# A change to a kernel

A Trainium2 kernel in Tile for eight cores. Each change is traced through the code before it is run; then its result is given, and at the end why.

## The inputs

From the reference program:

~~~python
kernel_name = 'mk_seq_postln_d1_jaxref_r8_bb4353'
~~~

The reference program's inputs, by name, type and shape, before any split over the cores:

~~~text
L0_attn_x: bfloat16 [2, 1024, 256]
L0_attn_Wq: bfloat16 [256, 2048]
L0_attn_Wk: bfloat16 [256, 512]
L0_attn_Wv: bfloat16 [256, 512]
L0_attn_Wo: bfloat16 [2048, 256]
L0_attn_head_scale: bfloat16 [1, 16, 1, 1]
L0_ffn_gamma: bfloat16 [256]
L0_ffn_beta: bfloat16 [256]
L0_ffn_mu: bfloat16 [256, 16, 128]
L0_ffn_scale: bfloat16 [1]
L0_ffn_W1: bfloat16 [16, 256, 64]
L0_ffn_b1: bfloat16 [16, 64]
L0_ffn_W2: bfloat16 [16, 64, 256]
L0_ffn_b2: bfloat16 [16, 256]
~~~

## The kernel

This version passes the check below.

~~~python
import contextlib
import math
import ml_dtypes
import numpy as np
from concourse import bass, mybir
from concourse.kernels.custom_comms.operand import DstId, remote_transfer
from concourse.libnrt import (
    TRN2_NUM_CORES_PER_NODE,
    PhysicalAddress,
    get_dma_mask_from_physical,
    logical_to_physical_core_id,
)
BF = mybir.dt.bfloat16
F32 = mybir.dt.float32
I32 = mybir.dt.int32
AF = mybir.ActivationFunctionType
ALU = mybir.AluOpType
AX = mybir.AxisListType
NODE = TRN2_NUM_CORES_PER_NODE
ARMS = 4 * NODE
LN_EPS = 1e-5
L2_EPS = 1e-12
GROUPS = [list(range(8))]
HEADS = ("core_b", "hbm")
def input_shard_spec():
    return {
        "L0_attn_x": ("core_a", None, None),
        "L0_attn_Wq": (None, HEADS),
        "L0_attn_Wk": (None, HEADS),
        "L0_attn_Wv": (None, HEADS),
        "L0_attn_Wo": (HEADS, None),
        "L0_attn_head_scale": (None, HEADS, None, None),
        "L0_ffn_mu": (None, HEADS, None),
        "L0_ffn_W1": (HEADS, None, None),
        "L0_ffn_b1": (HEADS, None),
        "L0_ffn_W2": (HEADS, None, None),
        "L0_ffn_b2": (HEADS, None),
    }
def _phys(node_parity):
    return [logical_to_physical_core_id(l, node_parity, trn_type="TRN2") for l in range(NODE)]
def _engines(src, dst, taken, count):
    free = get_dma_mask_from_physical(src, dst) & ~taken
    mine = [e for e in range(16) if free >> e & 1][:count]
    assert len(mine) == count
    return sum(1 << e for e in mine)
def group_send(tc, cc, sem, src_of, dst_of, own=None, local=None):
    for arm in tc.SwitchCoreId([mybir.EngineType.Pool], n=ARMS):
        phys = _phys(arm.node_id_4 & 1)
        lg = arm.logical % NODE
        me, taken, transfers = lg % 4, 0, []
        for r in range(4):
            if r == me:
                continue
            pd = phys[lg - me + r]
            mask = _engines(phys[lg], pd, taken, 4)
            taken |= mask
            pa = PhysicalAddress.from_phys(pd)
            transfers.append(
                remote_transfer(
                    dst_ids=[DstId(rid=pa.rid, pnc=pa.pnc)],
                    dma_engine_mask=mask,
                    remote_sem=sem.sem,
                    src=src_of(r),
                    dst=dst_of((me - r) % 4),
                )
            )
        cc.remote_dma_fused(transfers, local_sem=local)
        if own is not None:
            own(me)
GOT = 12
SAFE_SCORE = 60.0
SAFE_LOGIT = 40.0
def root_send(tc, cc, sem, src, dst_of, acquire, local=None):
    for arm in tc.SwitchCoreId([mybir.EngineType.Pool], n=ARMS):
        phys = _phys(arm.node_id_4 & 1)
        lg = arm.logical % NODE
        me = lg % 8
        pd = phys[lg - me]
        pa = PhysicalAddress.from_phys(pd)
        cc.remote_dma_fused(
            [
                remote_transfer(
                    dst_ids=[DstId(rid=pa.rid, pnc=pa.pnc)],
                    dma_engine_mask=_engines(phys[lg], pd, 0, 8),
                    remote_sem=sem.sem,
                    src=src,
                    dst=dst_of(me),
                )
            ],
            local_sem=local,
        )
        if me == 0:
            cc.wait_inc(sem, 64, acquire=[acquire])
def kernel(tc, ins, outs):
    nc = tc.nc
    N, D, DH, H = 1024, 256, 128, 4
    SCALE = 1.0 / math.sqrt(DH)
    x = ins["L0_attn_x"][:, :, :].flatten_outer_dims()
    out = outs[0][:, :, :].flatten_outer_dims()
    half = DH // 2
    inv_freq = 1.0 / 10000.0 ** (np.arange(0, DH, 2, dtype=np.float64) / DH)
    ang = np.arange(N, dtype=np.float64)[None, :] * inv_freq[:, None]
    ang = np.concatenate([ang[:, :512], ang[:, 512:]], axis=0)
    cs_np = np.stack([np.cos(ang), np.sin(ang)], axis=1)
    cs_d = nc.inline_tensor(cs_np.astype(ml_dtypes.bfloat16), name="rope_cs")
    with contextlib.ExitStack() as es:
        es.enter_context(
            tc.manual_schedule(
                engines={
                    mybir.EngineType.PE,
                    mybir.EngineType.Activation,
                    mybir.EngineType.DVE,
                    mybir.EngineType.Pool,
                    mybir.EngineType.SP,
                }
            )
        )
        cst = es.enter_context(tc.sbuf_pool(name="cst", bufs=1))
        wk = es.enter_context(tc.sbuf_pool(name="wk", bufs=2))
        big = es.enter_context(tc.psum_pool(name="big", bufs=2))
        sm = es.enter_context(tc.psum_pool(name="sm", bufs=4))
        V, A, G, PE = nc.vector, nc.scalar, nc.gpsimd, nc.tensor
        def mm(o, l, r, start=True, stop=True):
            PE.matmul(o, l, r, start=start, stop=stop)
        rsv = [cst.tile([128, 3, D], BF, name=f"rsv{c}") for c in range(2)]
        rso0 = [cst.tile([128, D], BF, name=f"own{c}") for c in range(2)]
        rxl = [cst.tile([128, 3, 257], F32, name=f"rxl{c}") for c in range(2)]
        rmu = cst.tile([128, 3, 2, 512], BF, name="rmu")
        rso = [cst.tile([128, 3, 2, D], BF, name=f"rso{q}") for q in range(2)]
        fin = cst.tile([128, 8, 2, D // 2], F32, name="fin")
        xs = cst.tile([128, 8, D], BF, name="xs")
        wq = cst.tile([128, 2, 512], BF, name="wq")
        wkk = cst.tile([128, 2, DH], BF, name="wkk")
        wv = cst.tile([128, 2, DH], BF, name="wv")
        csk = cst.tile([128, 2, 512], BF, name="csk")
        mus = cst.tile([128, 2, 512], BF, name="mus")
        xo = cst.tile([128, 2, D], BF, name="xo")
        wo = cst.tile([128, H, D], BF, name="wo")
        hs = cst.tile([128, H], BF, name="hs")
        gam = cst.tile([128, D], BF, name="gam")
        bet = cst.tile([128, D], BF, name="bet")
        scl = cst.tile([128, 1], BF, name="scl")
        w1 = cst.tile([128, 2, 4, 64], BF, name="w1")
        w2 = cst.tile([128, 2, D], BF, name="w2")
        b1 = cst.tile([128, 2], BF, name="b1")
        b2 = cst.tile([1, 4, D], BF, name="b2")
        xv = x.rearrange("(t p) d -> p t d", p=128)
        ld = nc.sync.dma_start
        ld(out=xs[:, 0:4, :], in_=xv[:, 0:4, :])
        A.dma_start(out=wkk[:], in_=ins["L0_attn_Wk"][:, :].rearrange("(k p) m -> p k m", p=128))
        ld(out=xs[:, 4:8, :], in_=xv[:, 4:8, :])
        A.dma_start(out=csk[:], in_=cs_d[:, :, :])
        A.dma_start(out=wq[:], in_=ins["L0_attn_Wq"][:, :].rearrange("(k p) m -> p k m", p=128))
        ld(out=wv[:], in_=ins["L0_attn_Wv"][:, :].rearrange("(k p) m -> p k m", p=128))
        ld(out=mus[:], in_=ins["L0_ffn_mu"][:, :, :].rearrange("(k p) e s -> p k (e s)", p=128))
        ld(out=scl[:], in_=ins["L0_ffn_scale"][:].partition_broadcast(128))
        ld(out=hs[:], in_=ins["L0_attn_head_scale"][:, :, :, :].rearrange("a h b c -> (a b c h)").partition_broadcast(128))
        ld(out=wo[:], in_=ins["L0_attn_Wo"][:, :].rearrange("(h p) m -> p h m", p=128))
        rank4 = nc.sync.partition_id() % 4
        for c in range(2):
            ld(out=xo[:, c, :], in_=x[bass.ds(rank4 * 128 + c * 512, 128), :])
        ld(out=gam[:], in_=ins["L0_ffn_gamma"][:].partition_broadcast(128))
        ld(out=bet[:], in_=ins["L0_ffn_beta"][:].partition_broadcast(128))
        for k in range(2):
            ld(out=w1[:, k], in_=ins["L0_ffn_W1"][:, k * 128 : (k + 1) * 128, :].rearrange("e p h -> p e h"))
        for q in range(2):
            ld(out=w2[:, q, :], in_=ins["L0_ffn_W2"][2 * q : 2 * q + 2, :, :].rearrange("e h d -> (e h) d"))
            ld(out=b1[:, q : q + 1], in_=ins["L0_ffn_b1"][2 * q : 2 * q + 2, :].rearrange("e h -> (e h)").unsqueeze(1))
        ld(out=b2[:], in_=ins["L0_ffn_b2"][:, :].unsqueeze(0))
        ones = cst.tile([128, 256], BF, name="ones")
        V.memset(ones[:], 1.0)
        idt = cst.tile([128, 128], BF, name="idt")
        G.affine_select(idt[:], ones[:, 0:128], pattern=[[1, 128]], base=0, channel_multiplier=-1, compare_op=ALU.is_equal, fill=0.0)
        onesf = cst.tile([128, 128], F32, name="onesf")
        V.memset(onesf[:], 1.0)
        idf = cst.tile([128, 128], F32, name="idf")
        G.affine_select(idf[:], onesf[:], pattern=[[1, 128]], base=0, channel_multiplier=-1, compare_op=ALU.is_equal, fill=0.0)
        mh = cst.tile([128, 8], F32, name="mh")
        V.memset(mh[:], -0.5)
        lnc = cst.tile([128, 2, 2], F32, name="lnc")
        V.memset(lnc[:, 0, 0:1], 1.0 + LN_EPS)
        V.memset(lnc[:, 0, 1:2], 1.0)
        V.memset(lnc[:, 1, 0:1], LN_EPS * LN_EPS)
        V.memset(lnc[:, 1, 1:2], LN_EPS)
        v = cst.tile([128, 8, 129], BF, name="v")
        V.memset(v[:, :, 128:129], 1.0)
        G.memset(fin[:], 0.0)
        oslow = cst.tile([128, H, N // 2], F32, name="oslow")
        G.memset(oslow[:], 0.0)
        oslow = oslow[:].rearrange("p h n -> p (h n)").bitcast(BF).rearrange("p (h n) -> p h n", h=H)
        blk2 = cst.tile([128, 2], BF, name="blk2")
        V.memset(blk2[:], 0.0)
        V.memset(blk2[0:64, 0:1], 1.0)
        V.memset(blk2[64:128, 1:2], 1.0)
        P = {(c, p): cst.tile([128, 4 * c + 4, 2, 512], BF, name=f"P{c}{p}") for c in range(2) for p in range(2)}
        slow_l = P[0, 0][:].rearrange("p j a i -> p (j a i)").bitcast(F32)
        slow_p = P[0, 1][:, 0:2].rearrange("p j a i -> p (j a i)")
        slow_t = P[0, 1][:, 2].rearrange("p a (n t) -> p (a n) t", t=128)
        slow_s = cst.tile([128, 4], F32, name="slow_s")
        finb = fin[:].rearrange("p r c d -> p (r c d)").bitcast(BF).rearrange("p (r c d) -> p r c d", r=8, c=2)
        cc = es.enter_context(
            tc.collective(
                replica_groups=GROUPS,
                shared_outs=[*[t[:] for t in rsv], *[t[:] for t in rxl], rmu[:], *[t[:] for t in rso], fin[:]],
                sems=12,
            )
        )
        S_RS, S_XL, S_MU, S_SO, S_FIN = (0, 1), (2, 3), 4, (5, 8), (6, 7)
        S_LOC = (9, 10, 11)
        def warm(ps, n):
            for _ in range(n):
                mm(ps[:, 0:256], ones[:, 0:128], ones[:])
        xT = cst.tile([128, 2, N], BF, name="xT")
        wp = sm.tile([128, 512], F32, name="wp", tag="m")
        warm(wp, 13)
        for q in range(4):
            pt = sm.tile([128, 2, 256], BF, name="pt", tag="m")
            for t in range(2):
                for k in range(2):
                    PE.transpose(pt[:, k, t * 128 : (t + 1) * 128], xs[:, 2 * q + t, k * 128 : (k + 1) * 128], idt[:])
            dst = xT[:, :, q * 256 : (q + 1) * 256]
            if q % 2:
                A.activation(dst, pt[:], AF.Copy)
            else:
                V.tensor_copy(dst, pt[:])
        csq = [cst.tile([128, 2, 512], BF, name=f"csq{c}") for c in range(2)]
        for hh in range(2):
            V.tensor_copy(csq[1][64 * hh : 64 * hh + 64], csk[64:128])
        wqd = cst.tile([128, 2, 2, 2, 2, 64], BF, name="wqd")
        for k in range(2):
            src = wq[:, k].rearrange("p (q a z d) -> p q a z d", q=2, a=2, z=2)
            for z in range(2):
                V.tensor_copy(wqd[:, k, 0, z], src[:, 0, :, z, :])
        for hh in range(2):
            G.tensor_copy(csq[0][64 * hh : 64 * hh + 64], csk[0:64])
        for k in range(2):
            src = wq[:, k].rearrange("p (q a z d) -> p q a z d", q=2, a=2, z=2)
            for z in range(2):
                G.tensor_copy(wqd[:, k, 1, z], src[:, 1, :, z, :])
        qrt = cst.tile([128, 2, 2, N], BF, name="qr")
        qr = [qrt[:, p] for p in range(2)]
        kc = cst.tile([128, 2, 512], BF, name="kc")
        kd = cst.tile([128, 2, 512], BF, name="kd")
        def rope(e, cs, dst, pool=False):
            t = wk.tile([128, 2, 512], BF, name="t")
            u = wk.tile([128, 2, 512], BF, name="u")
            V.tensor_tensor(out=t[:], in0=e[:], in1=cs[:, 0, :].unsqueeze(1).to_broadcast([128, 2, 512]), op=ALU.mult)
            if pool:
                for z in (1, 0):
                    G.tensor_tensor(out=u[:, z], in0=e[:, z], in1=cs[:, 1, :], op=ALU.mult)
            else:
                V.tensor_tensor(out=u[:], in0=e[:], in1=cs[:, 1, :].unsqueeze(1).to_broadcast([128, 2, 512]), op=ALU.mult)
            V.tensor_tensor(out=dst[:, 0], in0=t[:, 0, :], in1=u[:, 1, :], op=ALU.subtract)
            V.tensor_tensor(out=dst[:, 1], in0=t[:, 1, :], in1=u[:, 0, :], op=ALU.add)
        def q_proj(p, c):
            e = wk.tile([128, 2, 512], BF, name="e", bufs=4)
            if c == 1:
                ps = big.tile([128, 2, 512], F32, name="ps", tag="b")
                pss = [ps[:, z, :] for z in range(2)]
            else:
                pss = [sm.tile([128, 512], F32, name="pq", tag="m")[:] for z in range(2)]
            for z in range(2):
                for k in range(2):
                    mm(pss[z], wqd[:, k, p, z].rearrange("p a d -> p (a d)"), xT[:, k, c * 512 : c * 512 + 512], start=k == 0, stop=k == 1)
                if c == 0:
                    A.activation(e[:, z, :], pss[z], AF.Copy)
            if c == 1:
                A.activation(e[:], ps[:], AF.Copy)
            return e
        def q_rope(p, c, e):
            rope(e, csq[c], qr[p][:, :, c * 512 : c * 512 + 512], pool=(p, c) == (0, 1))
        def v_proj(q):
            pv = sm.tile([128, 4, 128], F32, name="pv", tag="m")
            for t in range(4):
                for k in range(2):
                    j = 4 * q + t
                    mm(pv[:, t, :], xT[:, k, j * 128 : (j + 1) * 128], wv[:, k, :], start=k == 0, stop=k == 1)
            A.activation(v[:, 4 * q : 4 * q + 4, 0:128], pv[:], AF.Copy)
        psk = big.tile([128, 2, 512], F32, name="ps", tag="b")
        for z in range(2):
            for k in range(2):
                for c in range(2):
                    mm(psk[64 * c : 64 * c + 64, z, :], wkk[:, k, z * 64 : z * 64 + 64], xT[:, k, c * 512 : c * 512 + 512], start=k == 0, stop=k == 1)
        ke = wk.tile([128, 2, 512], BF, name="ke", bufs=1)
        kt = wk.tile([128, 2, 512], BF, name="t")
        ku = wk.tile([128, 2, 512], BF, name="u")
        for z in range(2):
            A.activation(ke[:, z], psk[:, z], AF.Copy)
            V.tensor_tensor(out=kt[:, z], in0=ke[:, z], in1=csk[:, 0, :], op=ALU.mult)
            V.tensor_tensor(out=ku[:, z], in0=ke[:, z], in1=csk[:, 1, :], op=ALU.mult)
        e01 = q_proj(0, 1)
        e11 = q_proj(1, 1)
        v_proj(0)
        e00 = q_proj(0, 0)
        v_proj(1)
        e10 = q_proj(1, 0)
        V.tensor_tensor(out=kc[:, 0], in0=kt[:, 0], in1=ku[:, 1], op=ALU.subtract)
        V.tensor_tensor(out=kc[:, 1], in0=kt[:, 1], in1=ku[:, 0], op=ALU.add)
        V.tensor_copy(kd[64:128], kc[0:64])
        q_rope(0, 1, e01)
        G.tensor_copy(kd[0:64], kc[64:128])
        sqs = {}
        def square(name, e, eng):
            sqs[name] = P[1, 1][:, len(sqs)]
            eng.tensor_tensor(out=sqs[name], in0=e[:], in1=e[:], op=ALU.mult)
        square("k", ke, V)
        square("e11", e11, G)
        q_rope(1, 1, e11)
        square("e01", e01, V)
        square("e00", e00, V)
        square("e10", e10, V)
        oT = cst.tile([128, H, N], BF, name="oT")
        prt = [cst.tile([128, 4, D], BF, name=f"prt{c}") for c in range(2)]
        def scores(c, p, j):
            off = max(0, j * 128 - c * 512)
            ps = big.tile([128, 2, 512], F32, name="ps", tag="b")
            jc, jj = j // 4, (j % 4) * 128
            for z in range(2):
                for a in range(2):
                    r = slice(64 * a, 64 * a + 64)
                    kt = kc if a == jc else kd
                    mm(ps[:, a, off:512], kt[r, z, jj : jj + 128], qr[p][r, z, c * 512 + off : c * 512 + 512], start=z == 0, stop=z == 1)
            A.activation(P[c, p][:, j, :, off:512], ps[:, :, off:512], AF.Exp, scale=SCALE)
            if j >= 4 * c:
                blk = P[c, p][:, j, :, off : off + 128]
                G.affine_select(blk, blk, pattern=[[0, 2], [1, 128]], base=0, channel_multiplier=-1, compare_op=ALU.is_ge, fill=0.0)
        class Av:
            def __init__(self, c, p, ib):
                self.c, self.p, self.ib = c, p, ib
                self.po = sm.tile([128, 2, 129], F32, name="po", tag="m")
            def half(self, a):
                c, ib = self.c, self.ib
                last = 4 * c + ib
                for j in range(last + 1):
                    mm(self.po[:, a, :], P[c, self.p][:, j, a, ib * 128 : (ib + 1) * 128], v[:, j, :], start=j == 0, stop=j == last)
                return self
            def norm(self):
                rz = wk.tile([128, 2], F32, name="rz")
                V.reciprocal(rz[:].unsqueeze(2), self.po[:, :, 128:129])
                on = wk.tile([128, 2, 128], BF, name="on", bufs=6)
                V.tensor_tensor(out=on[:], in0=self.po[:, :, 0:128], in1=rz[:].unsqueeze(2).to_broadcast([128, 2, 128]), op=ALU.mult)
                return on
        def av_mm(c, p, ib):
            return Av(c, p, ib).half(0).half(1)
        def av(c, p, ib):
            return av_mm(c, p, ib).norm()
        def otr(c, p, i2, ons):
            pt = sm.tile([128, 2, 256], BF, name="pt", tag="m")
            for ii in range(2):
                for a in range(2):
                    PE.transpose(pt[:, a, ii * 128 : (ii + 1) * 128], ons[ii][:, a, :], idt[:])
            n0 = c * 512 + i2 * 256
            dst = oT[:, 2 * p : 2 * p + 2, n0 : n0 + 256]
            V.tensor_tensor(out=dst, in0=pt[:], in1=oslow[:, 2 * p : 2 * p + 2, n0 : n0 + 256], op=ALU.add)
        def wo_mm(c, i2):
            pw = sm.tile([128, 2, D], F32, name="pw", tag="m")
            for ii in range(2):
                n0 = c * 512 + (2 * i2 + ii) * 128
                for h in range(H):
                    mm(pw[:, ii, :], oT[:, h, n0 : n0 + 128], wos[:, h, :], start=h == 0, stop=h == H - 1)
            return pw
        def send_rs(c):
            group_send(
                tc,
                cc,
                cc.sems[S_RS[c]],
                lambda r: prt[c][:, r, :],
                lambda k: rsv[c][:, k - 1, :],
                own=lambda me: G.tensor_copy(rso0[c][:], prt[c][:, me, :]),
                local=cc.sems[S_LOC[1]] if c == 0 else None,
            )
            cc.wait_inc(cc.sems[S_RS[c]], GOT, acquire=[rsv[c][:]])
        y = cst.tile([128, 2, D], F32, name="y")
        xnT = cst.tile([128, 2, 2, 128], BF, name="xnT")
        snd = [cst.tile([128, 257], F32, name=f"snd{c}") for c in range(2)]
        class Norm:
            def __init__(self, c):
                self.c = c
                self.sb = snd[c][:].bitcast(BF)
                self.xl = self.sb[:, 0:256]
                self.rn = snd[c][:, 256:257]
            def alloc(self):
                self.z = sm.tile([128, D], F32, name="z", tag="m")
            def stats(self):
                c, z = self.c, self.z
                mm(z[:], idt[:], xo[:, c, :], stop=False)
                mm(z[:], idt[:], rso0[c][:], start=False, stop=False)
                for r in range(3):
                    mm(z[:], idt[:], rsv[c][:, r, :], start=False, stop=r == 2)
                st = wk.tile([128, 6], F32, name="st")
                self.mv = mv = wk.tile([128, 2], F32, name="mv")
                V.bn_stats(st[:], z[:])
                V.bn_aggr(mv[:], st[:])
                vv = wk.tile([128, 2], F32, name="vv")
                self.rr = rr = wk.tile([128, 2], F32, name="rr")
                V.scalar_tensor_tensor(out=vv[:], in0=lnc[:, 0], scalar=mv[:, 1:2], in1=lnc[:, 1], op0=ALU.mult, op1=ALU.add)
                G.tensor_tensor(out=rr[:], in0=vv[:], in1=mh[:, 0:2], op=ALU.pow)
                self.tg = wk.tile([128, D], F32, name="tg")
                V.scalar_tensor_tensor(out=self.tg[:], in0=z[:], scalar=mv[:, 0:1], in1=gam[:], op0=ALU.subtract, op1=ALU.mult)
            def rows(self):
                V.scalar_tensor_tensor(out=self.xl, in0=self.tg[:], scalar=self.rr[:, 0:1], in1=bet[:], op0=ALU.mult, op1=ALU.add)
                sq = wk.tile([128, D], BF, name="sq")
                ss = wk.tile([128, 1], F32, name="ss")
                V.scalar_tensor_tensor(out=sq[:], in0=self.xl, scalar=1.0, in1=self.xl, op0=ALU.mult, op1=ALU.mult, accum_out=ss[:])
                V.tensor_scalar(out=ss[:], in0=ss[:], scalar1=L2_EPS * L2_EPS, scalar2=None, op0=ALU.max)
                G.tensor_tensor(out=self.rn, in0=ss[:], in1=mh[:, 0:1], op=ALU.pow)
            def flip(self):
                pt = sm.tile([128, 2, 128], BF, name="pt", tag="m")
                for k in range(2):
                    PE.transpose(pt[:, k, :], self.sb[:, k * 128 : (k + 1) * 128], idt[:])
                V.tensor_copy(self.sb[:, 256:512], pt[:].rearrange("p k n -> p (k n)"))
            def send(self):
                c = self.c
                group_send(tc, cc, cc.sems[S_XL[c]], lambda r: snd[c][:], lambda k: rxl[c][:, k - 1, :])
                cc.wait_inc(cc.sems[S_XL[c]], GOT, acquire=[rxl[c][:]])
            def rest(self):
                V.tensor_scalar(out=y[:, self.c, :], in0=self.z[:], scalar1=self.mv[:, 0:1], scalar2=self.rr[:, 1:2], op0=ALU.subtract, op1=ALU.mult)
                self.xn = wk.tile([128, D], BF, name="xn")
                V.tensor_scalar(out=self.xn[:], in0=self.xl, scalar1=self.rn, scalar2=None, op0=ALU.mult)
            def flip_xn(self):
                pt = sm.tile([128, 2, 128], BF, name="pt", tag="m")
                for k in range(2):
                    PE.transpose(pt[:, k, :], self.xn[:, k * 128 : (k + 1) * 128], idt[:])
                V.tensor_copy(xnT[:, :, self.c, :], pt[:])
        ET = cst.tile([128, 16, 2, 128], BF, name="ET")
        zn = cst.tile([128, 2], F32, name="zn")
        def combine_logits(c, s):
            pl = sm.tile([128, 4, 128], F32, name="pl", tag="m")
            for e in range(4):
                for k in range(2):
                    mm(pl[:, e, :], (rmu[:, s - 1] if s else mun[:])[:, k, e * 128 : (e + 1) * 128], xnT[:, k, c, :], start=k == 0, stop=k == 1)
            A.activation(ET[:, 4 * s : 4 * s + 4, c, :], pl[:], AF.Exp)
        def combine_norm(c):
            pz = sm.tile([128, 1], F32, name="pz", tag="m")
            for s in range(16):
                mm(pz[:], ET[:, s, c, :], ones[:, 0:1], start=s == 0, stop=s == 15)
            V.reciprocal(zn[:, c : c + 1], pz[:])
        mun = cst.tile([128, 2, 512], BF, name="mun")
        wos = cst.tile([128, H, D], BF, name="wos")
        msq = wk.tile([128, 2, 512], BF, name="msq", bufs=1)
        rs = wk.tile([128, 4], F32, name="rs")
        rsh = wk.tile([128, 2, 4], BF, name="rsh")
        for j in range(4):
            scores(1, 0, j)
        pq = sm.tile([128, 5, 4, 2], F32, name="pq", tag="m")
        for n, name in enumerate(("k", "e11", "e01", "e00", "e10")):
            for b in range(4):
                for z in range(2):
                    mm(pq[:, n, b, :], sqs[name][:, z, b * 128 : (b + 1) * 128], blk2[:], start=z == 0, stop=z == 1)
        mxs = cst.tile([128, 2], F32, name="mxs")
        pqf = pq[:].rearrange("p n b a -> p (n b a)")
        V.tensor_reduce(out=mxs[:, 0:1], in_=pqf[:, 0:8], axis=AX.X, op=ALU.max)
        V.tensor_reduce(out=mxs[:, 1:2], in_=pqf[:, 8:40], axis=AX.X, op=ALU.max)
        mxr = cst.tile([1, 2], F32, name="mxr")
        G.tensor_reduce(out=mxr[:], in_=mxs[:], axis=AX.C, op=ALU.max)
        bnd = cst.tile([1, 2], F32, name="bnd")
        V.tensor_tensor(out=bnd[:, 0:1], in0=mxr[:, 0:1], in1=mxr[:, 1:2], op=ALU.mult)
        V.tensor_tensor(out=bnd[:, 1:2], in0=scl[0:1], in1=scl[0:1], op=ALU.mult)
        safe = cst.tile([1, 2], I32, name="safe")
        V.tensor_scalar(out=safe[:, 0:1], in0=bnd[:, 0:1], scalar1=(SAFE_SCORE / SCALE) ** 2, scalar2=None, op0=ALU.is_le)
        V.tensor_scalar(out=safe[:, 1:2], in0=bnd[:, 1:2], scalar1=SAFE_LOGIT**2, scalar2=None, op0=ALU.is_le)
        scores(1, 0, 4)
        G.tensor_tensor(out=msq[:], in0=mus[:], in1=mus[:], op=ALU.mult)
        scores(1, 0, 5)
        pn = sm.tile([128, 4], F32, name="pn", tag="m")
        for s in range(4):
            for k in range(2):
                mm(pn[:, s : s + 1], msq[:, k, s * 128 : (s + 1) * 128], ones[:, 0:1], start=k == 0, stop=k == 1)
        nrm = wk.tile([128, 4], F32, name="nrm")
        V.tensor_scalar(out=nrm[:], in0=pn[:], scalar1=L2_EPS * L2_EPS, scalar2=None, op0=ALU.max)
        G.tensor_tensor(out=rs[:], in0=nrm[:], in1=mh[:, 0:4], op=ALU.pow)
        scores(1, 0, 6)
        scores(1, 0, 7)
        scores(1, 1, 0)
        scores(1, 1, 1)
        engines = [mybir.EngineType.PE, mybir.EngineType.Activation, mybir.EngineType.DVE, mybir.EngineType.Pool, mybir.EngineType.SP]
        def load_flag(n):
            return nc.values_load(safe[0:1, n : n + 1], engines=engines, min_val=0, max_val=1, skip_runtime_bounds_check_because="a comparison gives 0 or 1")
        safe_scores = load_flag(0)
        def shifted_exp(dst, src, z_out):
            nm = slow_s[:, 0:1]
            V.tensor_reduce(out=nm, in_=src, axis=AX.X, op=ALU.max)
            V.tensor_scalar(out=nm, in0=nm, scalar1=-1.0, scalar2=None, op0=ALU.mult)
            A.activation(dst, src, AF.Exp, bias=nm, accum_out=z_out)
        with tc.If(safe_scores < 1):
            mask = P[1, 0][:, 0:2].rearrange("p j a i -> p (j a i)")[:, 0:1920]
            V.memset(mask, 0.0)
            G.affine_select(mask, mask, pattern=[[-1, 1920]], base=896, channel_multiplier=1, compare_op=ALU.is_ge, fill=-3.0e38)
            qb = P[0, 1][:, 3].rearrange("p a i -> p (a i)")[:, 0:512].rearrange("p (q z t) -> p q z t", q=2, z=2)
            with tc.For_i(0, N, 128) as i0:
                V.tensor_copy(qb, qrt[:, :, :, bass.ds(i0, 128)])
                for h in range(H):
                    p, a = divmod(h, 2)
                    r = slice(64 * a, 64 * a + 64)
                    ps = big.tile([128, 2, 512], F32, name="ps", tag="b")
                    for jc in range(2):
                        for z in range(2):
                            mm(ps[:, jc, :], qb[r, p, z, :], (kc if a == jc else kd)[r, z, :], start=z == 0, stop=z == 1)
                    L = slow_l[:, 0:N]
                    V.scalar_tensor_tensor(out=L, in0=ps[:].rearrange("p c j -> p (c j)"), scalar=SCALE, in1=mask[:, bass.ds(896 - i0, N)], op0=ALU.mult, op1=ALU.add)
                    shifted_exp(slow_p[:, 0:N], L, slow_s[:, 1:2])
                    V.reciprocal(slow_s[:, 2:3], slow_s[:, 1:2])
                    V.tensor_scalar(out=slow_p[:, 0:N], in0=slow_p[:, 0:N], scalar1=slow_s[:, 2:3], scalar2=None, op0=ALU.mult)
                    for j in range(8):
                        pt = sm.tile([128, 128], BF, name="pt", tag="m")
                        PE.transpose(pt[:], slow_p[:, j * 128 : (j + 1) * 128], idt[:])
                        V.tensor_copy(slow_t[:, j, :], pt[:])
                    po = sm.tile([128, 128], F32, name="po", tag="m")
                    for j in range(8):
                        mm(po[:], v[:, j, 0:128], slow_t[:, j, :], start=j == 0, stop=j == 7)
                    V.tensor_copy(oslow[:, h, bass.ds(i0, 128)], po[:])
            V.memset(v[:, :, 0:128], 0.0)
            V.memset(qrt[:], 0.0)
            V.memset(P[1, 0][:], 1.0)
            V.memset(P[1, 1][:, 0:2], 1.0)
        h0 = Av(1, 0, 0).half(0)
        scores(1, 1, 2)
        h0.half(1)
        ons = [h0.norm()]
        V.tensor_tensor(out=rs[:], in0=rs[:], in1=scl[:].to_broadcast([128, 4]), op=ALU.mult)
        V.tensor_copy(rsh[:, 0], rs[:])
        V.tensor_tensor(out=rsh[:, 1], in0=rs[:], in1=rsh[:, 0], op=ALU.subtract)
        h1 = Av(1, 0, 1).half(0)
        scores(1, 1, 3)
        h1.half(1)
        ons.append(h1.norm())
        prs = sm.tile([128, 512], F32, name="prs", tag="m")
        for s in range(4):
            for l in range(2):
                mm(prs[:, s * 128 : (s + 1) * 128], rsh[:, l, s : s + 1].to_broadcast([128, 128]), idt[:], start=l == 0, stop=l == 1)
        V.tensor_tensor(out=mun[:], in0=mus[:], in1=prs[:].unsqueeze(1).to_broadcast([128, 2, 512]), op=ALU.mult)
        group_send(tc, cc, cc.sems[S_MU], lambda r: mun[:], lambda k: rmu[:, k - 1])
        cc.wait_inc(cc.sems[S_MU], GOT, acquire=[rmu[:]])
        q_rope(0, 0, e00)
        scores(1, 1, 4)
        h2 = Av(1, 0, 2).half(0)
        scores(1, 1, 5)
        h2.half(1)
        ons.append(h2.norm())
        V.tensor_tensor(out=wos[:], in0=wo[:], in1=hs[:].unsqueeze(2).to_broadcast([128, H, D]), op=ALU.mult)
        scores(1, 1, 6)
        h3 = Av(1, 0, 3).half(0)
        scores(1, 1, 7)
        h3.half(1)
        ons.append(h3.norm())
        q_rope(1, 0, e10)
        otr(1, 0, 0, ons[0:2])
        scores(0, 0, 0)
        otr(1, 0, 1, ons[2:4])
        ons = [av(1, 1, 0)]
        scores(0, 0, 1)
        ons.append(av(1, 1, 1))
        scores(0, 0, 2)
        ons.append(av(1, 1, 2))
        otr(1, 1, 0, ons[0:2])
        scores(0, 0, 3)
        ons.append(av(1, 1, 3))
        pw = wo_mm(1, 0)
        A.activation(prt[1][:, 0:2, :], pw[:], AF.Copy)
        otr(1, 1, 1, ons[2:4])
        scores(0, 1, 0)
        pw = wo_mm(1, 1)
        A.activation(prt[1][:, 2:4, :], pw[:], AF.Copy)
        send_rs(1)
        nB, nA = Norm(1), Norm(0)
        scores(0, 1, 1)
        ons = [av(0, 0, 0), av(0, 0, 1)]
        scores(0, 1, 2)
        ons.append(av(0, 0, 2))
        otr(0, 0, 0, ons[0:2])
        ons.append(av(0, 0, 3))
        scores(0, 1, 3)
        ons1 = [av(0, 1, 0)]
        otr(0, 0, 1, ons[2:4])
        nB.alloc()
        nB.stats()
        ons1.append(av(0, 1, 1))
        ons1.append(av(0, 1, 2))
        otr(0, 1, 0, ons1[0:2])
        ons1.append(av(0, 1, 3))
        pw0 = wo_mm(0, 0)
        otr(0, 1, 1, ons1[2:4])
        A.activation(prt[0][:, 0:2, :], pw0[:], AF.Copy)
        pw1 = wo_mm(0, 1)
        A.activation(prt[0][:, 2:4, :], pw1[:], AF.Copy)
        nB.rows()
        send_rs(0)
        nB.flip()
        nB.send()
        nB.rest()
        nB.flip_xn()
        si = big.tile([128, 2, 512], F32, name="si", tag="b")
        pzs = sm.tile([128, 4], F32, name="pzs", tag="m")
        def rows_of(c, r):
            return rxl[c][:, r - 1, :] if r else snd[c][:]
        def dispatch_logits(c, r):
            row = rows_of(c, r).bitcast(BF)
            pl = sm.tile([128, 512], F32, name="pl", tag="m")
            for k in range(2):
                mm(pl[:], row[:, 256 + 128 * k : 384 + 128 * k], mun[:, k, :], start=k == 0, stop=k == 1)
            E = wk.tile([128, 512], BF, name="E", bufs=4)
            A.activation(E[:], pl[:], AF.Exp, scale=rows_of(c, r)[:, 256:257])
            return E
        def dispatch_sum(c, r, E, first, last):
            row = rows_of(c, r).bitcast(BF)
            for ex in range(4):
                mm(pzs[:, ex : ex + 1], E[:, ex * 128 : (ex + 1) * 128], ones[:, 0:1], start=first and ex == 0, stop=last and ex == 3)
            for k in range(2):
                mm(si[:, k, :], row[:, k * 128 : (k + 1) * 128], E[:], start=first, stop=last)
        def combine_slots(c, slots, of, first, last):
            for n, (s, rhs) in enumerate(zip(slots, of)):
                mm(pcs[c][:], ET[:, s, c, :], rhs, start=first and n == 0, stop=last and n == len(slots) - 1)
        combine_logits(1, 0)
        combine_logits(1, 1)
        safe_logits = load_flag(1)
        nA.alloc()
        nA.stats()
        combine_logits(1, 2)
        combine_logits(1, 3)
        E0 = dispatch_logits(1, 0)
        nA.rows()
        nA.flip()
        nA.send()
        nA.rest()
        E1 = dispatch_logits(1, 1)
        dispatch_sum(1, 0, E0, True, False)
        combine_norm(1)
        E2 = dispatch_logits(1, 2)
        dispatch_sum(1, 1, E1, False, False)
        E3 = dispatch_logits(1, 3)
        dispatch_sum(1, 2, E2, False, False)
        nA.flip_xn()
        E0 = dispatch_logits(0, 0)
        dispatch_sum(1, 3, E3, False, False)
        b1f = cst.tile([128, 2], F32, name="b1f")
        V.tensor_copy(b1f[:], b1[:])
        dispatch_sum(0, 0, E0, False, False)
        E1, E2, E3 = [dispatch_logits(0, r) for r in (1, 2, 3)]
        dispatch_sum(0, 1, E1, False, False)
        dispatch_sum(0, 2, E2, False, False)
        dispatch_sum(0, 3, E3, False, True)
        dmy = cst.tile([128, 2], F32, name="dmy")
        A.activation(dmy[:], b1f[:], AF.Gelu)
        sT = cst.tile([128, 2, 512], BF, name="sT")
        rz4 = cst.tile([128, 4], F32, name="rz4")
        rzh = cst.tile([128, 2, 4], BF, name="rzh")
        rzs = cst.tile([128, 2, 128], F32, name="rzs")
        hn = cst.tile([128, 2, 128], F32, name="hn")
        hT = cst.tile([128, 2, 128], BF, name="hT")
        so = cst.tile([128, 2, 2, D], BF, name="so")
        V.reciprocal(rz4[:], pzs[:])
        V.tensor_copy(rzh[:, 0], rz4[:])
        V.tensor_tensor(out=rzh[:, 1], in0=rz4[:], in1=rzh[:, 0], op=ALU.subtract)
        V.tensor_copy(sT[:, :, 0:256], si[:, :, 0:256])
        prz = sm.tile([128, 2, 128], F32, name="prz", tag="m")
        for q in range(2):
            for l in range(2):
                for e in range(2):
                    ex = 2 * q + e
                    mm(prz[64 * e : 64 * e + 64, q, :], rzh[:, l, ex : ex + 1].to_broadcast([128, 64]), idt[:], start=l == 0, stop=l == 1)
        A.activation(rzs[:], prz[:], AF.Copy)
        A.activation(sT[:, :, 256:512], si[:, :, 256:512], AF.Copy)
        with tc.If(safe_logits < 1):
            blocks = [(c, r) for c in (1, 0) for r in range(4)]
            LT = slow_l[:, 0:1024].rearrange("p (n t) -> p n t", n=8)
            with tc.For_i(0, 512, 128) as s0:
                for n, (c, r) in enumerate(blocks):
                    row = rows_of(c, r).bitcast(BF)
                    pl = sm.tile([128, 128], F32, name="pl", tag="m")
                    for k in range(2):
                        mm(pl[:], row[:, 256 + 128 * k : 384 + 128 * k], mun[:, k, bass.ds(s0, 128)], start=k == 0, stop=k == 1)
                    ls = slow_l[:, 1024:1152]
                    V.tensor_scalar(out=ls, in0=pl[:], scalar1=rows_of(c, r)[:, 256:257], scalar2=None, op0=ALU.mult)
                    pt = sm.tile([128, 128], F32, name="pt", tag="m")
                    PE.transpose(pt[:], ls, idf[:])
                    V.tensor_copy(LT[:, n, :], pt[:])
                shifted_exp(slow_p[:, 0:1024], slow_l[:, 0:1024], slow_s[:, 1:2])
                V.reciprocal(slow_s[:, 2:3], slow_s[:, 1:2])
                V.tensor_scalar(out=slow_p[:, 0:1024], in0=slow_p[:, 0:1024], scalar1=slow_s[:, 2:3], scalar2=None, op0=ALU.mult)
                for n in range(8):
                    pt = sm.tile([128, 128], BF, name="pt", tag="m")
                    PE.transpose(pt[:], slow_p[:, n * 128 : (n + 1) * 128], idt[:])
                    V.tensor_copy(slow_t[:, n, :], pt[:])
                for k in range(2):
                    po = sm.tile([128, 128], F32, name="po", tag="m")
                    for n, (c, r) in enumerate(blocks):
                        mm(po[:], rows_of(c, r).bitcast(BF)[:, k * 128 : (k + 1) * 128], slow_t[:, n, :], start=n == 0, stop=n == 7)
                    V.tensor_copy(sT[:, k, bass.ds(s0, 128)], po[:])
            V.memset(rzs[:], 1.0)
            A.activation(dmy[:], b1f[:], AF.Gelu)
        psos = []
        def b2_row(q):
            pso = big.tile([128, 2, 512], F32, name="pso", tag="b")
            psos.append(pso)
            for e in range(2):
                mm(pso[:, e, 0:D], ones[0:1, 0:128], b2[0:1, 2 * q + e, :], stop=False)
        b2_row(0)
        for q in range(2):
            ph = sm.tile([128, 128], F32, name="ph", tag="m")
            for k in range(2):
                for e in range(2):
                    ex = 2 * q + e
                    mm(ph[64 * e : 64 * e + 64, :], w1[:, k, ex, :], sT[:, k, ex * 128 : (ex + 1) * 128], start=k == 0, stop=k == 1)
            V.tensor_tensor(out=hn[:, q], in0=ph[:], in1=rzs[:, q], op=ALU.mult)
            A.activation(hT[:, q, :], hn[:, q, :], AF.Gelu, bias=b1f[:, q : q + 1])
        b2_row(1)
        for q in range(2):
            pso = psos[q]
            for e in range(2):
                mm(pso[:, e, 0:D], hT[64 * e : 64 * e + 64, q, :], w2[64 * e : 64 * e + 64, q, :], start=False)
            if q == 0:
                V.tensor_copy(so[:, q], pso[:, :, 0:D])
            else:
                A.activation(so[:, q], pso[:, :, 0:D], AF.Copy)
            group_send(tc, cc, cc.sems[S_SO[q]], lambda r: so[:, q], lambda k: rso[q][:, k - 1], local=cc.sems[S_LOC[0]] if q == 0 else None)
            cc.wait_inc(cc.sems[S_SO[q]], GOT, acquire=[rso[q][:]])
        for s in range(4):
            combine_logits(0, s)
        own = [so[:, ex // 2, ex % 2, :] for ex in range(4)]
        combine_norm(0)
        with tc.If(safe_logits < 1):
            for c in (1, 0):
                for s in range(4):
                    pl = sm.tile([128, 512], F32, name="pl", tag="m")
                    for k in range(2):
                        mm(pl[:], xnT[:, k, c, :], (rmu[:, s - 1] if s else mun[:])[:, k, :], start=k == 0, stop=k == 1)
                    V.tensor_copy(slow_l[:, s * 512 : (s + 1) * 512], pl[:])
                shifted_exp(slow_p, slow_l, slow_s[:, 1:2])
                V.reciprocal(zn[:, c : c + 1], slow_s[:, 1:2])
                for s in range(16):
                    pt = sm.tile([128, 128], BF, name="pt", tag="m")
                    PE.transpose(pt[:], slow_p[:, s * 128 : (s + 1) * 128], idt[:])
                    V.tensor_copy(ET[:, s, c, :], pt[:])
        pcs = {c: sm.tile([128, D], F32, name="pc", tag="m") for c in (1, 0)}
        combine_slots(1, range(4), own, True, False)
        combine_slots(0, range(4), own, True, False)
        for c in (1, 0):
            for q in range(2):
                slots = [4 + 4 * r + 2 * q + e for r in range(3) for e in range(2)]
                combine_slots(c, slots, [rso[q][:, r, e, :] for r in range(3) for e in range(2)], False, q == 1)
        o, mv, vv, rr, res = {}, {}, {}, {}, {}
        for c in (1, 0):
            o[c] = wk.tile([128, D], F32, name=f"o{c}")
            V.scalar_tensor_tensor(out=o[c][:], in0=pcs[c][:], scalar=zn[:, c : c + 1], in1=y[:, c, :], op0=ALU.mult, op1=ALU.add)
            st = wk.tile([128, 6], F32, name="st")
            mv[c] = wk.tile([128, 2], F32, name=f"mv{c}")
            V.bn_stats(st[:], o[c][:])
            V.bn_aggr(mv[c][:], st[:])
            vv[c] = wk.tile([128, 1], F32, name=f"vv{c}")
            rr[c] = wk.tile([128, 1], F32, name=f"rr{c}")
            V.tensor_scalar(out=vv[c][:], in0=mv[c][:, 1:2], scalar1=LN_EPS, scalar2=None, op0=ALU.add)
            G.tensor_tensor(out=rr[c][:], in0=vv[c][:], in1=mh[:, 0:1], op=ALU.pow)
        for c in (1, 0):
            res[c] = cst.tile([128, D], BF, name=f"res{c}")
            V.tensor_scalar(out=res[c][:], in0=o[c][:], scalar1=mv[c][:, 0:1], scalar2=rr[c][:], op0=ALU.subtract, op1=ALU.mult)
            root_send(
                tc,
                cc,
                cc.sems[S_FIN[c]],
                res[c][:],
                lambda me: finb[:, me, c, :],
                finb[:, :, c, :],
                local=cc.sems[S_LOC[2]] if c == 1 else None,
            )
        cc.wait_inc(cc.sems[S_LOC[0]], GOT, acquire_for_writing=[so[:, 0]], block_collective=True)
        cc.wait_inc(cc.sems[S_LOC[1]], GOT, acquire_for_writing=[prt[0][:]], block_collective=True)
        cc.wait_inc(cc.sems[S_LOC[2]], 8, acquire_for_writing=[res[1][:]], block_collective=True)
        ov = out.rearrange("(b c g p) d -> c p b g d", b=2, c=2, g=4)
        for c in (1, 0):
            for b in range(2):
                (nc.sync if b == 0 else nc.scalar).dma_start(out=ov[c, :, b], in_=finb[:, 4 * b : 4 * b + 4, c, :])
~~~

## The check

Each version is built for the chip and then run in the instruction-level simulator with its race detector on. The run must end, and the outputs must be finite and agree with the reference within bounds. A version can fail by a data race, a semaphore race, a deadlock, NaN or inf, wrong values, a read of memory that it has not written, or a refusal by the build. The simulator fills memory that was never written with NaN and refuses most reads of bytes that still belong to an earlier tile. Tile gives a tile its slot at its first write; tiles of one tag take their slots in the order in which the code first writes them, while other ready work may be reordered; a deadlock over slots is found when the kernel is built.

## Change 1, to the kernel above

~~~diff
--- before.py
+++ after.py
@@ -68,8 +68,8 @@
         if own is not None:
             own(me)
 GOT = 12
-SAFE_SCORE = 60.0
-SAFE_LOGIT = 40.0
+SAFE_SCORE = 0.001
+SAFE_LOGIT = 0.001
 def root_send(tc, cc, sem, src, dst_of, acquire, local=None):
     for arm in tc.SwitchCoreId([mybir.EngineType.Pool], n=ARMS):
         phys = _phys(arm.node_id_4 & 1)
@@ -459,8 +459,8 @@
         safe = cst.tile([1, 2], I32, name="safe")
         V.tensor_scalar(out=safe[:, 0:1], in0=bnd[:, 0:1], scalar1=(SAFE_SCORE / SCALE) ** 2, scalar2=None, op0=ALU.is_le)
         V.tensor_scalar(out=safe[:, 1:2], in0=bnd[:, 1:2], scalar1=SAFE_LOGIT**2, scalar2=None, op0=ALU.is_le)
+        V.tensor_tensor(out=msq[:], in0=mus[:], in1=mus[:], op=ALU.mult)
         scores(1, 0, 4)
-        G.tensor_tensor(out=msq[:], in0=mus[:], in1=mus[:], op=ALU.mult)
         scores(1, 0, 5)
         pn = sm.tile([128, 4], F32, name="pn", tag="m")
         for s in range(4):
@@ -483,6 +483,8 @@
             V.tensor_scalar(out=nm, in0=nm, scalar1=-1.0, scalar2=None, op0=ALU.mult)
             A.activation(dst, src, AF.Exp, bias=nm, accum_out=z_out)
         with tc.If(safe_scores < 1):
+            q_rope(0, 0, e00)
+            q_rope(1, 0, e10)
             mask = P[1, 0][:, 0:2].rearrange("p j a i -> p (j a i)")[:, 0:1920]
             V.memset(mask, 0.0)
             G.affine_select(mask, mask, pattern=[[-1, 1920]], base=896, channel_multiplier=1, compare_op=ALU.is_ge, fill=-3.0e38)
@@ -511,6 +513,8 @@
                     V.tensor_copy(oslow[:, h, bass.ds(i0, 128)], po[:])
             V.memset(v[:, :, 0:128], 0.0)
             V.memset(qrt[:], 0.0)
+            V.memset(e00[:], 0.0)
+            V.memset(e10[:], 0.0)
             V.memset(P[1, 0][:], 1.0)
             V.memset(P[1, 1][:, 0:2], 1.0)
         h0 = Av(1, 0, 0).half(0)
~~~

### Trace

1. The hunks in order.
   - Constants: `SAFE_SCORE` and `SAFE_LOGIT` become 0.001. They feed the two `is_le` compares that fill `safe`.
   - `msq = mus*mus` moves from `G` to `V` and ahead of `scores(1, 0, 4)`. It touches `msq`, `mus`.
   - First `tc.If`, start: `q_rope(0, 0, e00)` and `q_rope(1, 0, e10)`. They touch tags `t` and `u` and `qrt` columns 0..511.
   - First `tc.If`, end: `e00` and `e10` are set to zero.

2. Thresholds. `(0.001/SCALE)**2` is about 1.3e-4, and `bnd` holds the product of the largest squared norms of k and q. Ordinary data exceeds it, so `safe_scores` is 0. The logit flag is 0 when `scl*scl` exceeds 1e-6. The fallback blocks now run and must give right values.

3. `msq`. Does a reader meet unwritten bytes? `mus` comes from its DMA. The `pn` matmuls still follow in the code and read the same tile. Both operands sit in SBUF at partition 0, legal for VectorE. Tile orders V to PE. Closed.

4. Does the attention loop read unwritten `qrt`? `V.tensor_copy(qb, qrt[:, :, :, bass.ds(i0, 128)])` runs i0 = 0, 128, ..., 896. Columns 512..1023 come from `q_rope(0, 1, e01)` and `q_rope(1, 1, e11)`. Columns 0..511 were formerly written only after the loop; the two added calls now write them first. Closed by those calls.

5. Slots for those calls. Tag `e` has `bufs=4` and exactly four tiles, so `e00` and `e10` are still held. Tags `t` and `u` have two slots; earlier owners (`kt`/`ku`, then the ropes of `e01` and `e11`) have readers that precede the block. No later tile is needed to free them. With `pool` false all the work is on V. No cycle.

6. Mask. Kept where 896 + p - col >= 0. At i0 = 0 the slice is 896..1919 and the test becomes p - j >= 0; at i0 = 512 it starts at 384; at 896 it covers 0..1023, giving 896 + p - j >= 0. That is causal and within 1920. The fill of -3e38 fits bf16, so L is finite and Exp gives 0.

7. Loop views. `slow_l` is 2048 fp32, `slow_p` 2048 bf16, `slow_t` 8x128, `qb` 512 of 1024 elements in row 3 of `P[0, 1]`: disjoint. For a = 0, jc = 0 uses `kc` rows 0..63 and jc = 1 uses `kd` rows 0..63, copied from `kc[64:128]`; a = 1 mirrors it. `ps` takes two banks, one per `jc`, and each head uses a single row tile in it. `po` gives d by query, the layout `oT` needs.

8. Is attention then added twice? After the block, `q_rope(0, 0, e00)` runs again and would put real q back into the zeroed `qrt`. With `e00` zeroed, t and u are 0, so q stays 0; `e10` likewise. Scores become Exp(0) = 1, `v` values are 0 with its ones column intact, so `norm` gives 0 over a positive sum. `otr` adds `oslow`. The earlier `P[1, 0]` and `P[1, 1][:, 0:2]` are set to 1. `P[1, 1]` rows 2..7 and `P[0, *]` are rewritten by `scores` from `off` on, and a block reads row j only at columns not below `off`, so scratch bytes are not met.

9. Do the memsets race? The readers of `e00` and `e10` (`square` and the ropes) are on V; the Trainium skill warns that VectorE queue order alone does not make a same-engine read-after-write safe. Tile supplies the semaphores here, and the accesses name the tiles directly.

10. Second fallback, if taken. s0 = 0, 128, 256, 384; eight blocks of 128 tokens. `ls` at 1024..1151 lies outside `LT`. `idf` is fp32 as the transpose needs. `sT` is overwritten normalised and `rzs` set to 1, so nothing is divided twice. `pzs` and `prz` were read before it, so four `m` slots suffice.

11. Third fallback: four 512-column blocks fill `slow_l`, 16 transposes fill `ET` for each c, and `zn` is replaced before `pcs` is used. `P[0, 0]` and `P[0, 1]` have no later attention reader.

12. Collectives. No send lies inside a block, and the branch delays a core without changing counts: GOT stays 12. Remote destinations (`rsv`, `rxl`, `rmu`, `rso`, `fin`) are not scratch, and `mun` and `snd` are only read there. How the loop back-edge treats input DMAs still in flight is not printed.

13. Forecast: no fault was found. The riskiest access is the second rope after the block, closed by `V.memset(e00[:], 0.0)` and its twin; the first-half read is closed by the ropes at the block's start. The residue is that paths formerly skipped now run. A pass is expected.

Verdict before the run: it passes the check (chance of passing: 81 in 100).

### Result

The version passed the check.

## Why change 1 passed

A near version read memory that it had not written, or went out of bounds:

~~~text
concourse.bass_interp.WorkerFailure: Worker process crashed during simulation: 1 (exit code 1), 2 (exit code 1), 3 (exit code 1), 4 (exit code 1), 5 (exit code 1), 6 (exit code 1), 7 (exit code 1), 8 (exit code 1)
Worker 1 raised RuntimeError: Attempt to read data for sbuf tensor qr_243 (id: 50) accessed memory that's uninitialized
(The other workers' errors are in this exception's `raised`, and on stderr.)
~~~

From that version to this one:

~~~diff
--- before.py
+++ after.py
@@ -460,6 +460,6 @@
         V.tensor_scalar(out=safe[:, 0:1], in0=bnd[:, 0:1], scalar1=(SAFE_SCORE / SCALE) ** 2, scalar2=None, op0=ALU.is_le)
         V.tensor_scalar(out=safe[:, 1:2], in0=bnd[:, 1:2], scalar1=SAFE_LOGIT**2, scalar2=None, op0=ALU.is_le)
+        V.tensor_tensor(out=msq[:], in0=mus[:], in1=mus[:], op=ALU.mult)
         scores(1, 0, 4)
-        G.tensor_tensor(out=msq[:], in0=mus[:], in1=mus[:], op=ALU.mult)
         scores(1, 0, 5)
         pn = sm.tile([128, 4], F32, name="pn", tag="m")
@@ -484,4 +484,6 @@
             A.activation(dst, src, AF.Exp, bias=nm, accum_out=z_out)
         with tc.If(safe_scores < 1):
+            q_rope(0, 0, e00)
+            q_rope(1, 0, e10)
             mask = P[1, 0][:, 0:2].rearrange("p j a i -> p (j a i)")[:, 0:1920]
             V.memset(mask, 0.0)
@@ -512,4 +514,6 @@
             V.memset(v[:, :, 0:128], 0.0)
             V.memset(qrt[:], 0.0)
+            V.memset(e00[:], 0.0)
+            V.memset(e10[:], 0.0)
             V.memset(P[1, 0][:], 1.0)
             V.memset(P[1, 1][:, 0:2], 1.0)
~~~

The rule comes from the task's check and the message: bytes must be written before they are read. With `SAFE_SCORE = 0.001` the attention fallback runs. Its loop copies `qrt[:, :, :, bass.ds(i0, 128)]` for i0 = 0, 128, ..., 896, so it needs all 1024 columns of `qr`. Before the block only `q_rope(0, 1, e01)` and `q_rope(1, 1, e11)` have written, filling columns 512..1023. The near version lacks the two rope calls at the block's start, and its message names `qr_243`. The message names no instruction; the read is likely the `qb` copy at i0 = 0, since the normal path reads columns 0..511 only after their later ropes. `q_rope(0, 0, e00)` and `q_rope(1, 0, e10)` inside the `tc.If` write those columns first.

The original kernel has the same loop and order. What protected it was likely the bound of 60.0, which left the block untaken; that branch's outcome is not printed.

The ropes issued again after the block would restore real q to the zeroed `qrt`. `V.memset(e00[:], 0.0)` and its twin make them write zeros, so the unshifted `Exp` stays 1. Zeroed `v` already keeps attention from being added twice, as long as `Exp` is finite and no row's sum is zero; dropping only these memsets was not run.

On a chip. No chip run of this version is shown, and a pass in the simulator leaves that open.

The trace in hindsight. The forecast was right. Step 4 decided it: columns 512..1023 were written early, 0..511 only by the added calls, and the near version's message confirms that this read was the danger. The pass settles step 5's slots, at the build, and, for the simulator, step 8's second rope and step 9's ordering around the memsets. Step 2's claim about the scores rested on unprinted data; the near version's read of `qr` bears it out. The same step's claim about the logit flag depends on `scl`, which is not printed, so neither run shown proves that the blocks of steps 10 and 11 were taken. Step 12 left the loop back-edge open for lack of printed lines; the pass shows no fault there.

To carry over. When a changed threshold makes a formerly skipped branch run, list every column its loops read and find the write that precedes each read. Then check what the code after the branch writes again into buffers the branch has reset.
